# A change to a kernel

A Trainium2 kernel in raw Bass. Each change is traced through the code before it is run; then its result is given, and at the end why.

## The inputs

The reference program's inputs, by name, type and shape:

~~~text
x: float32 [8, 128, 256]
ctx_2048: float32 [8, 128, 256]
L0_attn_wq: float32 [256, 2048]
L0_attn_wk: float32 [256, 2048]
L0_attn_wv: float32 [256, 2048]
L0_attn_conv_q: float32 [4, 2048]
L0_attn_conv_k: float32 [4, 2048]
L0_attn_conv_v: float32 [4, 2048]
L0_attn_wfa: float32 [256, 128]
L0_attn_wfb: float32 [128, 16]
L0_attn_wb: float32 [256, 16]
L0_attn_wga: float32 [256, 128]
L0_attn_wgb: float32 [128, 2048]
L0_attn_a_log: float32 [16]
L0_attn_dt_bias: float32 [16]
L0_attn_o_norm_w: float32 [128]
L0_attn_wo: float32 [2048, 256]
L0_attn_ln1_w: float32 [256]
L0_attn_ln2_w: float32 [256]
L0_attn_w_gate: float32 [256, 1024]
L0_attn_w_up: float32 [256, 1024]
L0_attn_w_down: float32 [1024, 256]
L0_xattn_gamma: float32 []
L0_ffn_w_router: float32 [64, 256]
L0_ffn_w_gate: float32 [64, 256, 192]
L0_ffn_w_up: float32 [64, 256, 192]
L0_ffn_w_down: float32 [64, 192, 256]
L0_ffn_w_sh_gate: float32 [256, 192]
L0_ffn_w_sh_up: float32 [256, 192]
L0_ffn_w_sh_down: float32 [192, 256]
~~~

## The kernel

This version passes the check below. Parts that the changes do not touch are left out, as marked.

~~~python
from contextlib import ExitStack
import concourse.bass as bass
from concourse import mybir
ACT = mybir.ActivationFunctionType
ALU = mybir.AluOpType
F32 = mybir.dt.float32
BF16 = mybir.dt.bfloat16
F16 = mybir.dt.float16
U32 = mybir.dt.uint32
AX_X = mybir.AxisListType.X
P = 128
B = 8
D = 256
KD = D // P
TOK = B * P
H = 16
HALF = TOK // 2
I1 = 1024
NI = I1 // P
XH = 8
XD = P // XH
E = 64
K4 = 4
C = 32
ROW = D + E
SLOTS = E * C
I2 = 192
IH = I2 // 2
GRP = P // C
NG = E // GRP
RING = 7
XG = 4
QB = 32
NQ = P // QB
LOGQ = 5
CONST = {}
# ... lines 37 to 42 left out
NCONST = _at
HT_CONV, HT_G, HT_SB, HT = 0, 12, 12 + B, 12 + 2 * B
def constant_table(np):
# ... lines 46 to 49 left out
    def put(name, v):
        a, b = CONST[name]
        t[:, a:b] = v
# ... lines 53 to 61 left out
    put("ones", 1.0)
    put("iota", np.arange(E).reshape(NG, GRP).T.reshape(1, E))
    put("ranks", np.arange(C)[None, :])
    put("token", r + 1 + P * np.arange(B)[None, :])
# ... lines 66 to 68 left out
def need(eng, sem, count):
    if not isinstance(count, int) or count > 0:
        eng.wait_ge(sem, count)
def clear_semaphores(nc, sems):
    numbers = sorted(s.num for s in sems)
    runs, start = [], 0
    for i in range(1, len(numbers) + 1):
        if i == len(numbers) or numbers[i] != numbers[i - 1] + 1:
            runs.append(range(numbers[start], numbers[i - 1] + 1))
            start = i
    with nc.Block() as block:
        @block.sync
        def _(sp):
            for run in runs:
                sp.sem_clear(run)
class Room:
    def __init__(self, arena, start):
        self.arena, self.at = arena, start
# ... lines 87 to 100 left out
def halves(v):
    return v.rearrange("p b t -> p (b t)")
def build_prepare(nc, a, fixed, room, ps):
# ... lines 104 to 121 left out
    def const(name):
        return consts[:, CONST[name][0]:CONST[name][1]]
# ... lines 124 to 129 left out
    with ExitStack() as ctx:
        def sem(name):
            made.append(ctx.enter_context(nc.semaphore(name)))
            return made[-1]
# ... lines 134 to 141 left out
        def _(sp):
# ... lines 143 to 150 left out
            sp.dma_start(dtb, a["dt_bias"].partition_broadcast(P)).then_inc(w_in, 16)
            with nc.allow_non_contiguous_dma(reason="256 single weights, feature on partition"):
                for k in range(KD):
                    sp.dma_start(ln1[:, k:k + 1], a["ln1_w"].rearrange("(k p o) -> k p o", p=P, o=1)[k]).then_inc(w_in, 16)
            sp.dma_start(fixed["onw"], a["o_norm_w"].rearrange("(p o) -> p o", o=1)).then_inc(w_in, 16)
        W_ALL = 16 * 12
# ... lines 157 to 252 left out
def build_delta(nc, a, fixed, room, ps, wo, wo_in):
    consts, hT, lowg, heads, o_all = fixed["consts"], fixed["hT"], fixed["lowg"], fixed["heads"], fixed["o_all"]
    onw, mhalf = fixed["onw"], fixed["mhalf"]
    HB = B // 2
    SB = P // 2
    STEPS = 2
    def const(name):
        return consts[:, CONST[name][0]:CONST[name][1]]
    def half_words(*shape):
        n = 1
        for s in shape:
            n *= s
        v = room.take(n // 2).bitcast(F16)
        return v.rearrange("p (a b) -> p a b", b=shape[-1]) if len(shape) == 2 else v
# ... lines 267 to 298 left out
    def over_b(v, n):
        return v.unsqueeze(1).broadcast_to([P, B, n])
    def bank(v, n):
        return v[:, n * HB:(n + 1) * HB, :]
    def cols(v, n):
        return halves(v)[:, n * HALF:(n + 1) * HALF]
    made = []
    with ExitStack() as ctx:
        def sem(name):
            made.append(ctx.enter_context(nc.semaphore(name)))
            return made[-1]
        def sem2(name):
            return [sem(f"{name}{n}") for n in range(2)]
# ... lines 312 to 334 left out
        def all_bodies(body):
            for h in range(-1, H + 2):
                body(h, h % 2, h < H - 1, 0 <= h < H, 0 < h <= H, h > 1)
        @block.sync
        def _(sp):
            def load(dst, name, x, arrived):
                sp.dma_start(dst, a[name].rearrange("(k p) (h c) -> h p k c", p=P, c=P)[x]).then_inc(arrived, 16)
            def load_gate(x):
                sp.dma_start(wg, a["wgb"].rearrange("p (h c) -> h p c", c=P)[x]).then_inc(wg_in, 16)
            def more(x):
                return not isinstance(x, int) or x < H
# ... lines 346 to 375 left out
            def project(dst, w, n):
                for k in range(KD):
                    last = nc.tensor.matmul(cols(dst, n), w[:, k, :], hT[:, k, n * HALF:(n + 1) * HALF],
                                            start=(k == 0), stop=(k == KD - 1))
                return last
            def each(dst, lhs, rhs, some=range(B)):
                for b in some:
                    last = nc.tensor.matmul(dst[:, b, :], lhs(b), rhs(b), start=True, stop=True)
                return last
            def transposed(dst, src, some=range(B)):
                for b in some:
                    last = nc.tensor.transpose(dst[:, b, :], src(b), ident)
                return last
            def tiles(dst, lhs, rhs):
                for b in range(B):
                    for q in range(NQ):
                        s = slice(q * QB, (q + 1) * QB)
                        last = nc.tensor.matmul(dst[s, b, :], lhs[s, b, :], rhs[s, b, :], start=True, stop=True,
                                                tile_position=(q * QB, q * QB))
                return last
            def pairs(dst, dq, lhs, rhs, lq):
                for b in range(B):
                    for q in (0, 2):
                        i, o = slice((lq + q) * QB, (lq + q + 1) * QB), slice((dq + q) * QB, (dq + q + 1) * QB)
                        last = nc.tensor.matmul(dst[o, b, :], lhs[i, b, :], rhs[i, b, :], start=True, stop=True,
                                                tile_position=((lq + q) * QB, (dq + q) * QB))
                return last
# ... lines 403 to 405 left out
                def qk():
                    need(pe, gsilu_made, h - 1)
                    pe.wait_ge(qsilu_made, h + 1)
                    each(pb, lambda b: kp[:, b, :], lambda b: conv_q[:, b, :]).then_inc(qk_done, 1)
                def k_proj():
                    pe.wait_ge(wk_in, 16 * f + 16)
                    need(pe, lt_made, f)
                    project(pa, wk, 0)
                    project(pa, wk, 1).then_inc(kproj_done, 1)
                def q_proj(n):
                    if n == 0:
                        pe.wait_ge(wq_in, 16 * f + 16)
                        need(pe, pt_made, f)
                    last = project(pb, wq, n)
                    if n == 1:
                        last.then_inc(qproj_done, 1)
                def v_proj(n):
                    if n == 0:
                        pe.wait_ge(wv_in, 16 * h + 16)
                        if front:
                            pe.wait_ge(kconv_made, 3 * f + 3)
                        else:
                            pe.wait_ge(lt_made, h + 1)
                    last = project(pa, wv, n)
                    if n == 1:
                        last.then_inc(vproj_done, 1)
                def gate_proj(n):
                    if n == 0:
                        pe.wait_ge(wg_in, 16 * s + 16)
                        if front:
                            pe.wait_ge(kp_made, f + 1)
                        elif middle:
                            pe.wait_ge(pt_made, h + 1)
                        else:
                            need(pe, gsilu_made, s)
                    last = nc.tensor.matmul(cols(pb, n), wg, lowg[:, n * HALF:(n + 1) * HALF], start=True, stop=True)
                    if n == 1:
                        last.then_inc(gproj_done, 1)
                def cx(k):
                    if k == 1:
                        pe.wait_ge(ltc_made, h + 1)
                        need(pe, z6_made, h)
                    pe.wait_ge(x_made, 5 * h + k)
                    pe.nop(nofuse=True)
                    tiles(yc, ltc, xc).then_inc(cx_done, 1)
                def dz(k):
                    pe.wait_ge(yx_made, 5 * h + k)
                    pe.nop(nofuse=True)
                    tiles(dzc, yx, zc).then_inc(dz_done, 1)
                def turn_half(src, n, done):
                    for b in range(HB):
                        last = nc.tensor.transpose(turned[:, b, :], src[:, n * HB + b, :], ident)
                    last.then_inc(done, 1)
                def k_T(n):
                    if n == 0:
                        pe.wait_ge(ksilu_made, f + 1)
                        need(pe, qsum_made, 2 * f)
                    else:
                        pe.wait_ge(ksum_made, 2 * f + 1)
                    turn_half(conv_k, n, kT_done)
                def q_T(n):
                    if n == 0:
                        pe.wait_ge(qsilu_made, f + 1)
                        pe.wait_ge(ksum_made, 2 * f + 2)
                    else:
                        pe.wait_ge(qsum_made, 2 * f + 1)
                    turn_half(conv_q, n, qT_done)
                def rk_rows():
                    pe.wait_ge(rk_made, f + 1)
                    pe.wait_ge(qconv_made, 3 * f + 3)
                    transposed(pb, lambda b: rk[:, b:b + 1].broadcast_to([P, P])).then_inc(rkrep_done, 1)
                def v_T():
                    pe.wait_ge(vsilu_made, h + 1)
                    transposed(pa, lambda b: conv_v[:, b, :]).then_inc(vt_done, 1)
                def decay():
                    pe.wait_ge(gm_made, f + 1)
                    if middle:
                        pe.wait_ge(vp_made, h + 1)
                    else:
                        pe.wait_ge(kconv_made, 3 * f + 3)
                    for n in range(2):
                        last = nc.tensor.matmul(cols(pa, n), const("strict"), cols(gm, n), start=True, stop=True)
                    last.then_inc(diff_done, 1)
                def kk():
                    pe.wait_ge(kp_made, f + 1)
                    pe.wait_ge(dec_made, f + 1)
                    each(pa, lambda b: kp[:, b, :], lambda b: kp[:, b, :]).then_inc(kk_done, 1)
                def some(n):
                    return range(n * HB, (n + 1) * HB)
                def xr(n):
                    pe.wait_ge(z6_made, s + 1)
                    pe.wait_ge(v16_made, s + 1)
                    need(pe, head_made[n], s)
                    each(pd, lambda b: z7[other][:, b, :], lambda b: v16[:, b, :], some(n)).then_inc(xr_done[n], 1)
                def lu(step, n):
                    pe.wait_ge(u_made[n], 3 * s + step + 1)
                    each(pd, lambda b: lt[other][:, b, :], lambda b: u[:, b, :], some(n)).then_inc(lu_done[n], 1)
                def correct(step, n):
                    pe.wait_ge(r_made[n], 2 * s + step + 1)
                    each(pd, lambda b: z7[other][:, b, :], lambda b: r16[:, b, :], some(n)).then_inc(xr_done[n], 1)
                def outputs(n):
                    pe.wait_ge(u_made[n], 3 * s + 3)
                    each(pd, lambda b: pt[other][:, b, :], lambda b: u[:, b, :], some(n)).then_inc(o_done[n], 1)
                def o_T(n):
                    pe.wait_ge(ot_made[n], t + 1)
                    transposed(pd, lambda b: ot[:, b, :], some(n)).then_inc(ott_done[n], 1)
# ... lines 512 to 604 left out
            def squares(n, t):
                act.wait_ge(o_done[n], t + 1)
                for b in range(n * HB, (n + 1) * HB):
                    last = nc.scalar.activation(ot[:, b, :], pd[:, b, :], ACT.Square, accum_out=o_sum[:, b:b + 1])
                last.then_inc(osum_made[n], 1)
# ... lines 610 to 612 left out
                def u_copy(n):
                    act.wait_ge(xr_done[n], 3 * s + 1)
                    need(act, o_done[n], s)
                    nc.scalar.activation(bank(u, n), bank(pd, n), ACT.Copy).then_inc(u_made[n], 1)
                def squares_of(sums, done, made, freed, n):
                    act.wait_ge(done, 2 * f + n + 1)
                    if n == 0:
                        need(act, freed[0], freed[1])
                    for b in range(HB):
                        last = nc.scalar.activation(scrap[:, n * HB + b, :], turned[:, b, :], ACT.Square,
                                                    accum_out=sums[:, n * HB + b:n * HB + b + 1])
                    last.then_inc(made, 1)
                def k_squares(n):
                    squares_of(k_sum, kT_done, ksum_made, (rk_made, f), n)
                def q_squares(n):
                    squares_of(q_sum, qT_done, qsum_made, (rq_step, 4 * f), n)
# ... lines 629 to 705 left out
            def tap(conv, src, taps, tap0_made, conv_made, x, shift):
                if shift == 1:
                    dve.wait_ge(tap0_made, x + 1)
                else:
                    dve.wait_ge(conv_made, 3 * x + shift - 1)
                nc.vector.scalar_tensor_tensor(conv[:, :, shift:], src[:, :, :P - shift], taps[:, 3 - shift:4 - shift],
                                               conv[:, :, shift:], ALU.mult, ALU.add).then_inc(conv_made, 1)
# ... lines 713 to 715 left out
                def k_tap(shift):
                    tap(conv_k, pa, small[other][:, 4:8], ktap0_made, kconv_made, f, shift)
                def q_tap(shift):
                    tap(conv_q, pb, small[other][:, 0:4], qtap0_made, qconv_made, f, shift)
                def v_tap(shift):
                    tap(conv_v, pa, small[par][:, 8:12], vtap0_made, vconv_made, h, shift)
                def to_x(k):
                    dve.wait_ge(z_step, 6 * h + k + 1)
                    nc.vector.transpose(xc.rearrange("p b j -> p (b j)"), zc.rearrange("p b j -> p (b j)")).then_inc(x_made, 1)
                def level(k):
                    dve.wait_ge(cx_done, 5 * h + k)
                    nc.vector.tensor_tensor(yx, yc, over_b(const("ylevel")[:, (k - 1) * QB:k * QB], QB), ALU.mult).then_inc(yx_made, 1)
                def update(k):
                    dve.wait_ge(dz_done, 5 * h + k)
                    nc.vector.tensor_tensor(zc, zc, dzc, ALU.subtract).then_inc(z_step, 1)
                    to_x(k + 1)
                def normed(n):
                    if n == 0:
                        dve.wait_ge(ro_made, t + 1)
                    nc.vector.tensor_tensor(bank(ot, n), bank(pd, n), ro[:, n * HB:(n + 1) * HB].unsqueeze(2).broadcast_to([P, HB, P]),
                                            ALU.mult).then_inc(ot_made[n], 1)
                def head(n):
                    dve.wait_ge(ott_done[n], t + 1)
                    if n == 0:
                        dve.wait_ge(gsilu_made, t + 1)
                    nc.vector.scalar_tensor_tensor(o_all[:, t, n * HALF:(n + 1) * HALF], cols(pd, n), onw, cols(gates[par], n),
                                                   ALU.mult, ALU.mult).then_inc(head_made[n], 1)
                def residual(step, n):
                    dve.wait_ge(lu_done[n], 2 * s + step + 1)
                    dve.wait_ge(rest_made[n], 2 * s + step + 1)
                    nc.vector.tensor_tensor(bank(r16, n), bank(rest, n), bank(pd, n), ALU.subtract).then_inc(r_made[n], 1)
                def corrected(step, n):
                    dve.wait_ge(xr_done[n], 3 * s + step + 2)
                    nc.vector.tensor_tensor(bank(u, n), bank(u, n), bank(pd, n), ALU.add).then_inc(u_made[n], 1)
# ... lines 750 to 850 left out
                def leave(step, n):
                    pool.wait_ge(u_made[n], 3 * s + step + 1)
                    nc.gpsimd.tensor_tensor(bank(rest, n), bank(vp[other], n), bank(u, n), ALU.subtract).then_inc(rest_made[n], 1)
# ... lines 854 to 898 left out
                    nc.gpsimd.tensor_tensor(gm, dec, over_b(const("before"), P), ALU.mult).then_inc(strict_made, 1)
# ... lines 900 to 915 left out
def build_mlp(nc, a, fixed, room, ps, wo, wo_in):
# ... lines 917 to 931 left out
    with ExitStack() as ctx:
        def sem(name):
            return ctx.enter_context(nc.semaphore(name))
# ... lines 935 to 941 left out
        def _(sp):
            sp.dma_start(w_gate, a["w_gate"].rearrange("(k p) n -> p k n", p=P)).then_inc(w_in, 16)
            sp.dma_start(w_up, a["w_up"].rearrange("(k p) n -> p k n", p=P)).then_inc(w_in, 16)
            sp.dma_start(w_down, a["w_down"].rearrange("(c p) n -> p c n", p=P)).then_inc(w_in, 16)
            sp.dma_start(xr, a["x"].rearrange("b t d -> t b d")).then_inc(x_in, 16)
            with nc.allow_non_contiguous_dma(reason="256 single weights, feature on partition"):
                for k in range(KD):
                    sp.dma_start(ln2[:, k:k + 1], a["ln2_w"].rearrange("(k p o) -> k p o", p=P, o=1)[k]).then_inc(x_in, 16)
        def tok_cols(b):
            return ps[:, b * D:(b + 1) * D]
        def gate_ps(c):
            return ps[:, (c % 2) * 2 * TOK:(c % 2) * 2 * TOK + TOK]
        def up_ps(c):
            return ps[:, (c % 2) * 2 * TOK + TOK:(c % 2) * 2 * TOK + 2 * TOK]
# ... lines 956 to 1025 left out
        def _(pool):
            pool.wait_ge(ms_made, B)
            nc.gpsimd.tensor_scalar(tmp, ms, 1.0 / D, 1e-6, ALU.mult, ALU.add).then_inc(pool_step, 1)
            pool.wait_ge(pool_step, 1)
            nc.gpsimd.tensor_tensor(rms, tmp, fixed["mhalf"].broadcast_to([P, B]), ALU.pow).then_inc(rms_made, 1)
            pool.wait_ge(x_in, 48)
            nc.gpsimd.tensor_tensor(xr, xr, xa, ALU.add).then_inc(xr_made, 1)
def layernorm_stats(nc, dve, pool_like, x, stats, mv, done, step):
    for b in range(B):
        nc.vector.bn_stats(stats[:, b, :], x[:, b, :]).then_inc(step, 1)
    for b in range(B):
        dve.wait_ge(step, b + 1)
        nc.vector.bn_aggr(mv[:, b, :], stats[:, b, :]).then_inc(done, 1)
def gate_up_loads(sp, a, ring, g, slot, arrived):
    wgu = ring["wgu"][slot]
    for j, name in enumerate(("e_gate", "e_up")):
        sp.dma_start(wgu[:, j].rearrange("p e k n -> p e (k n)"),
                     a[name].rearrange("(g e) (p k) n -> g p e (k n)", e=GRP, k=KD)[g]).then_inc(arrived, 16)
def down_load(sp, a, ring, g, slot, arrived):
    wd = ring["wd"][slot]
    sp.dma_start(wd[0:IH].rearrange("p e c n -> p e (c n)"),
                 a["e_down"].rearrange("(g e) (p c) n -> g p e (c n)", e=GRP, c=2)[g]).then_inc(arrived, 16)
LOADS = 3 * 16
def build_cross(nc, a, fixed, room, ps, ring, ring_in):
# ... lines 1050 to 1052 left out
    NJ = XH // 2
# ... lines 1054 to 1066 left out
    def bank(i):
        return ps[:, i * HALF:(i + 1) * HALF]
# ... lines 1069 to 1071 left out
    NU = NJ * 2
    with ExitStack() as ctx:
        def sem(name):
            return ctx.enter_context(nc.semaphore(name))
# ... lines 1076 to 1081 left out
        def ctx_in(b):
            return cb_in[0] if isinstance(b, int) and b < 2 else cb_in[1]
        def sequences(eng, body):
            body(0, 0, False)
            body(1, 1, False)
            with eng.Fori(1, B // 2 - 1) as i:
                body(i * 2, 0, False)
                body(i * 2 + 1, 1, False)
            body(B - 2, 0, False)
            body(B - 1, 1, True)
        @block.sync
        def _(sp):
            sp.dma_start(gam, a["gamma"].partition_broadcast(P)).then_inc(gam_in, 16)
            rows = a["ctx"].rearrange("b p l -> p b l")
            sp.dma_start(cb[:, 0:2, :], rows[:, 0:2, :]).then_inc(cb_in[0], 16)
            sp.dma_start(cb[:, 2:B, :], rows[:, 2:B, :]).then_inc(cb_in[1], 16)
            for g in range(RING):
                gate_up_loads(sp, a, ring, g, g, ring_in[g])
                down_load(sp, a, ring, g, g, ring_in[g])
# ... lines 1101 to 1129 left out
            def scores(b, par, un):
                j, q = un // 2, un % 2
                need(pe, exp_made, NU * b + un - 1)
                nc.tensor.matmul(bank(un % 2), yb[par][:, q * P:(q + 1) * P],
                                 cm[par][:, 2 * j:2 * j + 2, :].rearrange("p o l -> p (o l)"),
                                 start=True, stop=True).then_inc(s_done, 1)
            def ctx_T(b, par):
                pe.wait_ge(ctx_in(b), 16)
                need(pe, cT_made, b)
                for l in range(2):
                    last = nc.tensor.transpose(bank(5)[:, l * P:(l + 1) * P], cb[:, b, l * P:(l + 1) * P], ident)
                last.then_inc(cT_done, 1)
            def transposes(b, un):
                pe.wait_ge(exp_made, NU * b + un + 1)
                need(pe, pT_made, NU * b + un - 1)
                for o in range(2):
                    for l in range(2):
                        last = nc.tensor.transpose(bank(2 + un % 2)[:, (2 * o + l) * P:(2 * o + l + 1) * P],
                                                   pr[un % 2][:, o, l * P:(l + 1) * P], ident)
                last.then_inc(pT_done, 1)
            def values(b, par, un):
                j, q = un // 2, un % 2
                pe.wait_ge(pT_made, NU * b + un + 1)
                if un == 0:
                    pe.wait_ge(cT_made, b + 1)
                    need(pe, ret_made, b)
                for o in range(2):
                    for l in range(2):
                        last = nc.tensor.matmul(res_ps[:, q, 2 * j + o, :], prT[un % 2][:, o, l, :], cT[par][:, l, 2 * j + o, :],
                                                start=(l == 0), stop=(l == 1))
                last.then_inc(res_done, 1)
            def result_T(b):
                pe.wait_ge(ret_made, b + 1)
                need(pe, x2_made, b)
                for q in range(2):
                    last = nc.tensor.transpose(rT_ps[:, q * P:(q + 1) * P], ret[:, q].rearrange("p h c -> p (h c)"), ident)
                last.then_inc(rT_done, 1)
            def start(b, par):
                pe.wait_ge(yb_made, b + 1)
                pe.wait_ge(cm_made, 2 * b + 2)
# ... lines 1170 to 1203 left out
            def maxima(b, un):
                dve.wait_ge(s_done, NU * b + un + 1)
                need(dve, exp_made, NU * b + un - 1)
                nc.vector.tensor_reduce(nmax[:, un % 2, :], bank(un % 2).rearrange("p (o l) -> p o l", o=2), AX_X, ALU.max,
                                        negate=True).then_inc(max_made, 1)
            def copy_T(b, un):
                dve.wait_ge(pT_done, NU * b + un + 1)
                need(dve, res_done, NU * b + un - 1)
                nc.vector.tensor_copy(prT[un % 2].rearrange("p o l q -> p (o l q)"), bank(2 + un % 2)).then_inc(pT_made, 1)
            def copy_ctx(b, par):
                dve.wait_ge(cT_done, b + 1)
                if not (isinstance(b, int) and b < 2):
                    dve.wait_ge(res_done, NU * b - NU)
                dve.wait_ge(ones_made, 2)
                nc.vector.tensor_copy(cT[par][:, :, :, 0:XD], cT_ps).then_inc(cT_made, 1)
            def divide(b):
                dve.wait_ge(res_done, NU * b + NU)
                need(dve, rT_done, b)
                nc.vector.reciprocal(rec, res_ps[:, :, :, XD:XD + 1]).then_inc(rec_made, 1)
                dve.wait_ge(rec_made, b + 1)
                nc.vector.tensor_tensor(ret, res_ps[:, :, :, 0:XD], rec.broadcast_to([P, 2, XH, XD]), ALU.mult).then_inc(ret_made, 1)
            def add(b):
                dve.wait_ge(rT_done, b + 1)
                nc.vector.scalar_tensor_tensor(x1[:, b, :], rT_ps, gam, x1[:, b, :], ALU.mult, ALU.add).then_inc(x2_made, 1)
            def body(b, par, last_one):
                started = not (isinstance(b, int) and b == 0)
                for un in range(NU):
                    copy_T(b, un)
                    if un + 2 < NU:
                        maxima(b, un + 2)
                    elif not last_one:
                        maxima(b + 1, un + 2 - NU)
                    if un == 0 and started:
                        divide(b - 1)
                    if un == 2 and started:
                        add(b - 1)
                    if un == NU // 2 and not last_one:
                        copy_ctx(b + 1, 1 - par)
            copy_ctx(0, 0)
            maxima(0, 0)
            maxima(0, 1)
            sequences(dve, body)
            divide(B - 1)
            add(B - 1)
        @block.scalar
        def _(act):
            def body(b, par):
                for un in range(NU):
                    act.wait_ge(max_made, NU * b + un + 1)
                    need(act, pT_done, NU * b + un - 1)
                    for o in range(2):
                        last = nc.scalar.activation(pr[un % 2][:, o, :], bank(un % 2)[:, o * D:(o + 1) * D], ACT.Exp,
                                                    bias=nmax[:, un % 2, o:o + 1])
                    last.then_inc(exp_made, 1)
            body(0, 0)
            body(1, 1)
            with act.Fori(1, B // 2) as i:
                body(i * 2, 0)
                body(i * 2 + 1, 1)
def build_experts(nc, a, fixed, room, ps, scratch, ring, ring_in, out):
    consts, x2, mhalf = fixed["consts"], fixed["x1"], fixed["mhalf"]
    def const(name):
        return consts[:, CONST[name][0]:CONST[name][1]]
    ident, quarter = const("ident"), const("quarter")
    idf32, idx = fixed["idf"], fixed["idx"]
    xfT, total = fixed["xfT"], fixed["acc"]
    PARTS = 3
    EH = E // 2
    xg = room.take(NG, ROW)
    early = Room(room.arena, room.at - NG * ROW)
    xf = early.take(B, D)
    oh = [early.take(B, EH).bitcast(F16) for _ in range(K4)]
    who = [early.take(B, EH).bitcast(F16) for _ in range(K4)]
    m2 = [early.take(B, EH).bitcast(F16) for _ in range(2)]
    tmp = [early.take(B, EH).bitcast(F16) for _ in range(2)]
    assert early.at <= room.at
    wr = Room(room.arena, early.at - B * EH).take(D)
    tokens = room.take(TOK // 2).bitcast(F16)
    early = Room(room.arena, room.at)
    xT = [room.take(KD, P) for _ in range(2)]
    sg = [room.take(I2) for _ in range(2)]
    gu = [room.take(I2) for _ in range(2)]
    guT = [room.take(2, P) for _ in range(2)]
    wsg, wsu = early.take(KD, I2), early.take(KD, I2)
    wfull = early.take(B, E)
    ohp = [early.take(B, C // 2).bitcast(F16) for _ in range(K4)]
    assert early.at <= room.at
    early = Room(room.arena, room.at)
    yw, yr = [room.take(D) for _ in range(2)], [room.take(D) for _ in range(2)]
    yp = [room.take(PARTS, D // 2).bitcast(BF16) for _ in range(2)]
    back = [room.take(TOK // 2).bitcast(BF16) for _ in range(2)]
    smT = early.take(2, TOK)
    wsd = early.take(2, D)
    assert early.at <= room.at
    wsel = [room.take(GRP) for _ in range(2)]
    wslot = room.take(NG)
    wrT = room.take(KD, E)
    stats, mv = room.take(B, 6), room.take(B, 2)
    r1, r2 = room.take(B), room.take(B)
    top = room.take(B, 8)
    choice = room.take(B, 8).bitcast(U32)
    cf = room.take(B, K4 // 2).bitcast(F16)
    ex = room.take(B, K4)
    sm = room.take(B, 1)
    mb = room.take(B, EH).bitcast(F16)
    pps16 = room.take(B, EH).bitcast(F16)
    ones16, before16 = room.take(P // 2).bitcast(F16), room.take(P // 2).bitcast(F16)
    iota16, ranks16 = room.take(EH).bitcast(F16), room.take(C // 2).bitcast(F16)
    pos = room.take(K4, B // 2).bitcast(F16)
    def bank(i):
        return ps[:, i * HALF:(i + 1) * HALF]
    hps = ps[:, 0:2 * TOK].rearrange("p (b k t) -> p b k t", b=B, k=KD)
    wps = bank(4)[:, 0:KD * E].rearrange("p (k e) -> p k e", k=KD)
    lps = bank(5).rearrange("p (b e) -> p b e", b=B)
    pps = bank(6).rearrange("p (b e) -> p b e", b=B)
    tps = bank(7)[:, 0:NG]
    acc = ps[:, 4 * HALF:8 * HALF].rearrange("p (b d) -> p b d", b=B)
    def two_banks(i):
        return ps[:, i * HALF:(i + 2) * HALF]
    sh_gate_ps, sh_up_ps = [two_banks(0), two_banks(4)], [two_banks(2), two_banks(0)]
    with ExitStack() as ctx:
        def sem(name):
            return ctx.enter_context(nc.semaphore(name))
        wr_in, ws_in, tokens_in, rows_out = sem("wr_in"), sem("ws_in"), sem("tokens_in"), sem("rows_out")
        stat_step, stat_made, r_step, xf_made = sem("rstat_step"), sem("rstat_made"), sem("rr_step"), sem("xf_made")
        wrT_done, wrT_made, xfT_done, xfT_made, lg_done = sem("wrT_done"), sem("wrT_made"), sem("xfT_done"), sem("xfT_made"), sem("lg_done")
        cvt, step, ex_in, ex_made = sem("f16_made"), sem("route_step"), sem("ex_in"), sem("rexp_made")
        wexp_in, wexp_made, wfull_made = sem("wexp_in"), sem("wexp_made"), sem("wfull_made")
        oh_made, m_made, pos_done, pps_made = sem("one_hot_made"), sem("choice_made"), sem("pos_done"), sem("pps_made")
        who_made, ohp_made, table_done, idx_made = sem("who_made"), sem("ohp_made"), sem("table_done"), sem("idx_made")
        sh_gate_done, sh_up_done, sh_sg_made, sh_m_made = sem("sh_gate_done"), sem("sh_up_done"), sem("sh_sg_made"), sem("sh_m_made")
        xg_in = [sem(f"xg_in{i}") for i in range(NG)]
        xT_done, xT_made, gu_done, sg_made, gu_made = sem("xT_done"), sem("xT_made"), sem("gu_done"), sem("esg_made"), sem("gu_made")
        guT_done, guT_made, y_done = sem("guT_done"), sem("guT_made"), sem("y_done")
        wsel_made, w_made, yw_made, y1_made, yr_made, y2_made, y3_made = (
            sem("wsel_made"), sem("w_made"), sem("yw_made"), sem("y1_made"), sem("yr_made"), sem("y2_made"), sem("y3_made"))
        back_made, acc_done, total_made, out_done = sem("back_made"), sem("acc_done"), sem("total_made"), sem("out_done")
        block = ctx.enter_context(nc.Block())
        rows = scratch["rows"][1:TOK + 1].rearrange("(b t) c -> t b c", t=P)
        @block.sync
        def _(sp):
            sp.dma_start(wr[0:E], a["w_router"]).then_inc(wr_in, 16)
            for dst, name in ((wsg, "sh_gate"), (wsu, "sh_up")):
                sp.dma_start(dst, a[name].rearrange("(k p) n -> p k n", p=P)).then_inc(ws_in, 16)
            sp.dma_start(wsd[0:IH], a["sh_down"].rearrange("(c p) n -> p c n", p=IH)).then_inc(ws_in, 16)
            sp.dma_start(scratch["rows"][0:1], a["empty"]).then_inc(rows_out, 16)
            sp.dma_start(tokens, a["tokens"].partition_broadcast(P)).then_inc(tokens_in, 16)
            sp.wait_ge(xf_made, B)
            sp.dma_start(rows[:, :, 0:D], xf).then_inc(rows_out, 16)
            sp.wait_ge(wfull_made, 1)
            with nc.allow_non_contiguous_dma(reason="64 weights per token"):
                sp.dma_start(rows[:, :, D:ROW], wfull).then_inc(rows_out, 16)
            for g in range(RING, NG):
                slot = g % RING
                sp.wait_ge(gu_done, g - RING + 1)
                gate_up_loads(sp, a, ring, g, slot, ring_in[slot])
                sp.wait_ge(y_done, g - RING + 1)
                down_load(sp, a, ring, g, slot, ring_in[slot])
        @block.tensor
        def _(pe):
            def shared(c, w, dst, some, done):
                for n in some:
                    for k in range(KD):
                        last = nc.tensor.matmul(dst[0:IH, n * HALF:(n + 1) * HALF], w[:, k, c * IH:(c + 1) * IH],
                                                xfT[:, k, n * HALF:(n + 1) * HALF], start=(k == 0), stop=(k == KD - 1))
                if 1 in some:
                    last.then_inc(done, 1)
            pe.wait_ge(wr_in, 16)
            for k in range(KD):
                last = nc.tensor.transpose(wps[:, k, :], wr[0:E, k * P:(k + 1) * P], ident[0:E, 0:E])
            last.then_inc(wrT_done, 1)
            for b in range(B):
                pe.wait_ge(xf_made, b + 1)
                for k in range(KD):
                    last = nc.tensor.transpose(hps[:, b, k, :], xf[:, b, k * P:(k + 1) * P], ident)
                if b % 2:
                    last.then_inc(xfT_done, 1)
            pe.wait_ge(wrT_made, 1)
            for b in range(B):
                if b % 2 == 0:
                    pe.wait_ge(xfT_made, b // 2 + 1)
                for k in range(KD):
                    last = nc.tensor.matmul(lps[:, b, :], xfT[:, k, b * P:(b + 1) * P], wrT[:, k, :],
                                            start=(k == 0), stop=(k == KD - 1))
            last.then_inc(lg_done, 1)
            pe.wait_ge(ws_in, 48)
            shared(0, wsg, sh_gate_ps[0], (0, 1), sh_gate_done)
            shared(0, wsu, sh_up_ps[0], (0, 1), sh_up_done)
            pe.wait_ge(m_made, 1)
            pe.wait_ge(cvt, 2)
            for b in range(B):
                for b2 in range(b + 1):
                    last = nc.tensor.matmul(pps[:, b, :], before16 if b2 == b else ones16, mb[:, b2, :],
                                            start=(b2 == 0), stop=(b2 == b))
            last.then_inc(pos_done, 1)
            pe.wait_ge(wexp_in, 1)
            shared(1, wsg, sh_gate_ps[1], (0, 1), sh_gate_done)
            pe.wait_ge(sh_sg_made, 1)
            shared(1, wsu, sh_up_ps[1], (0, 1), sh_up_done)
            pe.wait_ge(who_made, K4)
            for j in range(K4):
                pe.wait_ge(ohp_made, j + 1)
                for b in range(B):
                    for q in range(GRP):
                        last = nc.tensor.matmul(tps[q * C:(q + 1) * C], ohp[j][:, b, :],
                                                who[j].rearrange("p b (q g) -> p b q g", q=GRP)[:, b, q, :],
                                                start=(j == 0 and b == 0), stop=(j == K4 - 1 and b == B - 1), tile_position=(0, q * C))
            last.then_inc(table_done, 1)
            pe.wait_ge(sh_m_made, 2)
            pe.wait_ge(idx_made, 2)
            for b in range(B):
                for c in range(2):
                    nc.tensor.matmul(acc[:, b, :], smT[0:IH, c, b * P:(b + 1) * P], wsd[0:IH, c, :],
                                     start=(c == 0 and b % 2 == 0), stop=False)
            def tokens_T(g):
                pe.wait_ge(xg_in[g], 16)
                need(pe, xT_made, g)
                for k in range(KD):
                    last = nc.tensor.transpose(bank(0)[:, k * P:(k + 1) * P],
                                               xg[:, g, 0:D].rearrange("p (c k) -> p k c", k=KD)[:, k, :], ident)
                last.then_inc(xT_done, 1)
            def gate_up(g):
                s = g % RING
                pe.wait_ge(xT_made, g + 1)
                pe.wait_ge(ring_in[s], LOADS * turn(g, RING))
                need(pe, gu_made, g)
                for e in range(GRP):
                    for k in range(KD):
                        last = nc.tensor.matmul(bank(1)[e * C:(e + 1) * C, 0:2 * I2].rearrange("p (j n) -> p j n", j=2),
                                                xT[g % 2][:, k, e * C:(e + 1) * C], ring["wgu"][s][:, :, e, k, :],
                                                start=(k == 0), stop=(k == KD - 1))
                last.then_inc(gu_done, 1)
            def hidden_T(g):
                pe.wait_ge(gu_made, g + 1)
                need(pe, guT_made, g)
                for c in range(2):
                    last = nc.tensor.transpose(bank(2)[0:IH, c * P:(c + 1) * P],
                                               gu[g % 2].rearrange("p (i c) -> p c i", c=2)[:, c, :], ident)
                last.then_inc(guT_done, 1)
            def down(g):
                s = g % RING
                pe.wait_ge(guT_made, g + 1)
                need(pe, yw_made, g)
                need(pe, y1_made, g)
                for e in range(GRP):
                    for c in range(2):
                        last = nc.tensor.matmul(bank(3)[e * C:(e + 1) * C, 0:D], guT[g % 2][0:IH, c, e * C:(e + 1) * C],
                                                ring["wd"][s][0:IH, e, c, :], start=(c == 0), stop=(c == 1))
                last.then_inc(y_done, 1)
            def combine(g, some):
                if some[0] == 0:
                    pe.wait_ge(back_made, g + 1)
                    pe.wait_ge(y3_made, g + 1)
                for b in some:
                    for p in range(PARTS):
                        last = nc.tensor.matmul(acc[:, b, :], back[g % 2][:, b * P:(b + 1) * P], yp[g % 2][:, p, :],
                                                start=False, stop=(g == NG - 1 and p == PARTS - 1 and b % 2 == 1))
                    if g == NG - 1 and b % 2:
                        last.then_inc(acc_done, 1)
                if g < NG - 1 and some[-1] == B - 1:
                    last.then_inc(acc_done, 1)
            tokens_T(0)
            gate_up(0)
            for g in range(NG):
                if g + 1 < NG:
                    tokens_T(g + 1)
                hidden_T(g)
                if g + 1 < NG:
                    gate_up(g + 1)
                if g:
                    combine(g - 1, (0, 1, 2, 3))
                down(g)
                if g:
                    combine(g - 1, (4, 5, 6, 7))
            combine(NG - 1, tuple(range(B)))
        @block.scalar
        def _(act):
            nc.scalar.activation(ones16, const("ones"), ACT.Copy).then_inc(cvt, 1)
            nc.scalar.activation(before16, const("before"), ACT.Copy).then_inc(cvt, 1)
            nc.scalar.activation(iota16, const("iota"), ACT.Copy).then_inc(cvt, 1)
            nc.scalar.activation(ranks16, const("ranks"), ACT.Copy).then_inc(cvt, 1)
            act.wait_ge(wrT_done, 1)
            nc.scalar.activation(wrT, wps, ACT.Copy).then_inc(wrT_made, 1)
            for i in range(B // 2):
                act.wait_ge(xfT_done, i + 1)
                nc.scalar.activation(xfT[:, :, 2 * i * P:2 * (i + 1) * P].rearrange("p k (b t) -> p b k t", b=2),
                                     hps[:, 2 * i:2 * i + 2], ACT.Copy).then_inc(xfT_made, 1)
            act.wait_ge(wexp_in, 1)
            nc.scalar.activation(wfull, wfull, ACT.Exp).then_inc(wexp_made, 1)
            act.wait_ge(ex_in, 1)
            nc.scalar.activation(ex, ex, ACT.Exp).then_inc(ex_made, 1)
            act.wait_ge(sh_gate_done, 1)
            nc.scalar.activation(smT[0:IH, 0, :], sh_gate_ps[0][0:IH], ACT.Silu).then_inc(sh_sg_made, 1)
            act.wait_ge(pos_done, 1)
            nc.scalar.activation(pps16, pps, ACT.Copy).then_inc(pps_made, 1)
            act.wait_ge(sh_gate_done, 2)
            nc.scalar.activation(smT[0:IH, 1, :], sh_gate_ps[1][0:IH], ACT.Silu).then_inc(sh_sg_made, 1)
            def gate(g):
                act.wait_ge(gu_done, g + 1)
                need(act, gu_made, g - 1)
                nc.scalar.activation(sg[g % 2], bank(1)[:, 0:I2], ACT.Silu).then_inc(sg_made, 1)
            gate(0)
            for g in range(NG):
                if g + 1 < NG:
                    gate(g + 1)
                act.wait_ge(y_done, g + 1)
                act.wait_ge(w_made, g + 1)
                need(act, y3_made, g - 1)
                nc.scalar.activation(yw[g % 2], bank(3)[:, 0:D], ACT.Copy, scale=wslot[:, g:g + 1]).then_inc(yw_made, 1)
                need(act, acc_done, g - 1)
                nc.scalar.activation(yp[g % 2][:, 0, :], bank(3)[:, 0:D], ACT.Copy, scale=wslot[:, g:g + 1]).then_inc(y1_made, 1)
                act.wait_ge(yr_made, g + 1)
                nc.scalar.activation(yp[g % 2][:, 1, :], yr[g % 2], ACT.Copy).then_inc(y2_made, 1)
            for b in range(0, B, 2):
                act.wait_ge(total_made, b // 2 + 1)
                act.dma_start(out.rearrange("b t d -> t b d")[:, b:b + 2, :], total[:, b:b + 2, :]).then_inc(out_done, 16)
            act.wait_ge(out_done, 16 * (B // 2))
        @block.vector
        def _(dve):
            n = [0]
            def then(ins):
                n[0] += 1
                ins.then_inc(step, 1)
                dve.wait_ge(step, n[0])
            layernorm_stats(nc, dve, None, x2, stats, mv, stat_made, stat_step)
            dve.wait_ge(r_step, 2)
            for b in range(B):
                nc.vector.tensor_scalar(xf[:, b, :], x2[:, b, :], mv[:, b, 0:1], r2[:, b:b + 1],
                                        ALU.subtract, ALU.mult).then_inc(xf_made, 1)
            dve.wait_ge(lg_done, 1)
            for b in range(B):
                last = nc.vector.max(top[:, b, :], lps[:, b, :])
            then(last)
            nc.vector.tensor_tensor(ex, top[:, :, 0:K4], top[:, :, 0:1].broadcast_to([P, B, K4]), ALU.subtract).then_inc(ex_in, 1)
            for b in range(B):
                last = nc.vector.max_index(choice[:, b, :], top[:, b, :], lps[:, b, :])
            then(last)
            then(nc.vector.tensor_copy(cf, choice[:, :, 0:K4]))
            nc.vector.tensor_tensor(wfull, lps, top[:, :, 0:1].broadcast_to([P, B, E]), ALU.subtract).then_inc(wexp_in, 1)
            dve.wait_ge(cvt, 4)
            for j in range(K4):
                nc.vector.tensor_tensor(oh[j], iota16.unsqueeze(1).broadcast_to([P, B, E]),
                                        cf[:, :, j:j + 1].broadcast_to([P, B, E]), ALU.is_equal).then_inc(oh_made, 1)
            dve.wait_ge(oh_made, 2)
            nc.vector.tensor_tensor(m2[0], oh[0], oh[1], ALU.add)
            dve.wait_ge(oh_made, 4)
            then(nc.vector.tensor_tensor(m2[1], oh[2], oh[3], ALU.add))
            nc.vector.tensor_tensor(mb, m2[0], m2[1], ALU.add).then_inc(m_made, 1)
            dve.wait_ge(ex_made, 1)
            then(nc.vector.tensor_reduce(sm.rearrange("p b o -> p (b o)"), ex, AX_X, ALU.add))
            then(nc.vector.reciprocal(sm, sm))
            dve.wait_ge(wexp_made, 1)
            nc.vector.tensor_tensor(wfull, wfull, sm.broadcast_to([P, B, E]), ALU.mult).then_inc(wfull_made, 1)
            for j in range(K4):
                nc.vector.tensor_tensor(who[j], oh[j], const("token").unsqueeze(2).broadcast_to([P, B, E]), ALU.mult).then_inc(who_made, 1)
            dve.wait_ge(pps_made, 1)
            for j in range(K4):
                then(nc.vector.tensor_tensor(tmp[j % 2], oh[j], pps16, ALU.mult))
                with nc.allow_low_precision("whole numbers up to 1024"):
                    then(nc.vector.tensor_reduce(pos[:, j, :], tmp[j % 2], AX_X, ALU.add))
                nc.vector.tensor_tensor(ohp[j], ranks16.unsqueeze(1).broadcast_to([P, B, C]),
                                        pos[:, j, :].unsqueeze(2).broadcast_to([P, B, C]), ALU.is_equal).then_inc(ohp_made, 1)
            def sh_product(c):
                dve.wait_ge(sh_sg_made, c + 1)
                dve.wait_ge(sh_up_done, c + 1)
                nc.vector.tensor_tensor(smT[0:IH, c, :], smT[0:IH, c, :], sh_up_ps[c][0:IH], ALU.mult).then_inc(sh_m_made, 1)
            sh_product(0)
            dve.wait_ge(table_done, 1)
            nc.vector.tensor_copy(idx, tps).then_inc(idx_made, 1)
            nc.vector.tensor_copy(idf32, tps).then_inc(idx_made, 1)
            sh_product(1)
            def token_copy(g):
                dve.wait_ge(xT_done, g + 1)
                need(dve, gu_done, g - 1)
                nc.vector.tensor_copy(xT[g % 2].rearrange("p k c -> p (k c)"), bank(0)[:, 0:D]).then_inc(xT_made, 1)
            def weights(g):
                nc.vector.tensor_tensor(wsel[g % 2], xg[:, g, D + GRP * g:D + GRP * (g + 1)], quarter, ALU.mult).then_inc(wsel_made, 1)
                dve.wait_ge(wsel_made, g + 1)
                nc.vector.tensor_reduce(wslot[:, g:g + 1], wsel[g % 2], AX_X, ALU.add).then_inc(w_made, 1)
            def hidden(g):
                dve.wait_ge(sg_made, g + 1)
                need(dve, guT_done, g - 1)
                nc.vector.tensor_tensor(gu[g % 2], sg[g % 2], bank(1)[:, I2:2 * I2], ALU.mult).then_inc(gu_made, 1)
            token_copy(0)
            weights(0)
            hidden(0)
            dve.wait_ge(tokens_in, 16)
            for g in range(NG):
                if g + 1 < NG:
                    token_copy(g + 1)
                    weights(g + 1)
                dve.wait_ge(guT_done, g + 1)
                need(dve, y_done, g - 1)
                nc.vector.tensor_copy(guT[g % 2][0:IH].rearrange("p c n -> p (c n)"), bank(2)[0:IH, 0:2 * P]).then_inc(guT_made, 1)
                need(dve, acc_done, g - 1)
                nc.vector.tensor_scalar(back[g % 2], tokens, idf32[:, g:g + 1], None, ALU.is_equal).then_inc(back_made, 1)
                if g + 1 < NG:
                    hidden(g + 1)
                dve.wait_ge(yw_made, g + 1)
                dve.wait_ge(y1_made, g + 1)
                need(dve, y2_made, g - 1)
                nc.vector.tensor_tensor(yr[g % 2], yw[g % 2], yp[g % 2][:, 0, :], ALU.subtract).then_inc(yr_made, 1)
                dve.wait_ge(y2_made, g + 1)
                nc.vector.tensor_tensor(yp[g % 2][:, 2, :], yr[g % 2], yp[g % 2][:, 1, :], ALU.subtract).then_inc(y3_made, 1)
            for i in range(B // 2):
                dve.wait_ge(acc_done, NG + i)
                nc.vector.tensor_tensor(total[:, 2 * i:2 * i + 2, :], x2[:, 2 * i:2 * i + 2, :], acc[:, 2 * i:2 * i + 2, :],
                                        ALU.add).then_inc(total_made, 1)
        @block.gpsimd
        def _(pool):
            pool.wait_ge(stat_made, B)
            nc.gpsimd.tensor_scalar(r1, mv[:, :, 1], 1e-5, None, ALU.add).then_inc(r_step, 1)
            pool.wait_ge(r_step, 1)
            nc.gpsimd.tensor_tensor(r2, r1, mhalf.broadcast_to([P, B]), ALU.pow).then_inc(r_step, 1)
            pool.wait_ge(idx_made, 2)
            pool.wait_ge(rows_out, 48)
            for g in range(NG):
                nc.gpsimd.indirect_dma_start(xg[:, g, :], None, scratch["rows"], bass.IndirectOffsetOnAxis(idx[:, g:g + 1], 0),
                                             bounds_check=TOK, oob_is_err=True).then_inc(xg_in[g], 16)
def turn(g, n):
    return g // n + 1
NAMES = {
    "x": "x", "ctx": "ctx_2048", "wq": "L0_attn_wq", "wk": "L0_attn_wk", "wv": "L0_attn_wv", "conv_q": "L0_attn_conv_q",
    "conv_k": "L0_attn_conv_k", "conv_v": "L0_attn_conv_v", "wfa": "L0_attn_wfa", "wfb": "L0_attn_wfb", "wb": "L0_attn_wb",
    "wga": "L0_attn_wga", "wgb": "L0_attn_wgb", "a_log": "L0_attn_a_log", "dt_bias": "L0_attn_dt_bias",
    "o_norm_w": "L0_attn_o_norm_w", "wo": "L0_attn_wo", "ln1_w": "L0_attn_ln1_w", "ln2_w": "L0_attn_ln2_w",
    "w_gate": "L0_attn_w_gate", "w_up": "L0_attn_w_up", "w_down": "L0_attn_w_down", "gamma": "L0_xattn_gamma",
    "w_router": "L0_ffn_w_router", "e_gate": "L0_ffn_w_gate", "e_up": "L0_ffn_w_up", "e_down": "L0_ffn_w_down",
    "sh_gate": "L0_ffn_w_sh_gate", "sh_up": "L0_ffn_w_sh_up", "sh_down": "L0_ffn_w_sh_down",
}
ARENA = 53200
def decoder_kernel(nc, a, out, scratch):
    with ExitStack() as ctx:
        arena = ctx.enter_context(nc.sbuf_tensor("arena", [P, ARENA], F32))
        psum = ctx.enter_context(nc.psum_tensor("psum", [P, 8 * HALF], F32))
        wo_in = ctx.enter_context(nc.semaphore("wo_in"))
        ring_in = [ctx.enter_context(nc.semaphore(f"ring_in{i}")) for i in range(RING)]
        ps = psum[:, :]
        base = Room(arena, 0)
        fixed = {"consts": base.take(NCONST), "mhalf": base.take(1), "onw": base.take(1), "x0": base.take(B, D)}
        low = base.at
        fixed["hT"] = base.take(KD, TOK)
        fixed["lowg"] = base.take(TOK)
        fixed["heads"] = base.take(H, HT)
        after_prepare = base.at
        prep = Room(arena, after_prepare)
        clear_semaphores(nc, build_prepare(nc, a, fixed, prep, ps))
        fixed["o_all"] = base.take(H, TOK)
        split = (KD + 1) * TOK // D
        wo = [Room(arena, low).take(split, D), Room(arena, ARENA - (H - split) * D).take(H - split, D)]
        clear_semaphores(nc, build_delta(nc, a, fixed, base, ps, wo, wo_in))
        assert base.at <= ARENA - (H - split) * D
        fixed["x1"] = Room(arena, low).take(B, D)
        build_mlp(nc, a, fixed, Room(arena, after_prepare + H * TOK), ps, wo, wo_in)
        rest = Room(arena, low + B * D)
        ring = {"wgu": [], "wd": []}
        for _ in range(RING):
            ring["wgu"].append(rest.take(2, GRP, KD, I2))
            ring["wd"].append(rest.take(GRP, 2, D))
        fixed["idf"] = rest.take(NG)
        fixed["idx"] = rest.take(NG).bitcast(U32)
        fixed["xfT"] = Room(arena, low - B * D).take(KD, TOK)
        fixed["acc"] = Room(arena, low - B * D).take(B, D)
        fixed["ctx"] = Room(arena, low - B * D).take(B, D)
        build_cross(nc, a, fixed, Room(arena, rest.at), ps, ring, ring_in)
        build_experts(nc, a, fixed, Room(arena, rest.at), ps, scratch, ring, ring_in, out)
def kernel(**inputs):
    import numpy as np
    import concourse.bacc as bacc
    from concourse.bass_utils import run_bass_kernel_spmd
    nc = bacc.Bacc("TRN2", target_bir_lowering=False, num_devices=1)
    arrays, a = {}, {}
    for name, full in NAMES.items():
        v = np.ascontiguousarray(inputs[full])
        if v.ndim == 0:
            v = v.reshape(1)
        arrays["in_" + name] = v
    arrays["in_consts"] = constant_table(np)
    arrays["in_tokens"] = np.arange(1, TOK + 1).astype(np.float16)
    arrays["in_empty"] = np.zeros((1, ROW), np.float32)
    for key, v in arrays.items():
        a[key[3:]] = nc.dram_tensor(key, v.shape, mybir.dt.from_np(v.dtype), kind="ExternalInput").ap()
    out = nc.dram_tensor("out", (B, P, D), F32, kind="ExternalOutput").ap()
    scratch = {"rows": nc.dram_tensor("rows", (TOK + 1, ROW), F32, kind="Internal").ap()}
    decoder_kernel(nc, a, out, scratch)
    got = run_bass_kernel_spmd(nc, [arrays], core_ids=[0])
    return got.results[0]["out"]
~~~

## The check

Each version is built for the chip and then run in the instruction-level simulator with its race detector on. The run must end, and the outputs must be finite and agree with the reference within bounds. A version can fail by a data race, a semaphore race, a deadlock, NaN or inf, wrong values, a read of memory that it has not written, or a refusal by the build. The simulator fills memory that was never written with NaN and refuses most reads of bytes that still belong to an earlier tile. The race detector takes semaphore waits and drains, with what follows from them, as order. Queue order serves between TensorE's matmuls and transposes, except in the row-tile case below; on another engine it does not order a compute instruction's write after an earlier compute instruction's read, whatever the distance. It also counts as data races, when nothing orders them, two engines on one PSUM bank and 32-partition quadrant, reads included; two matmuls from different row tiles of one tiling mode into one bank and quadrant; and two Pool instructions in which different Q7 cores both read or both write the same 16 partitions, the cores being counted from each operand's start partition. A wait on an engine's compute instruction covers its earlier compute instructions. Most reads of SBUF or PSUM bytes last written under another tensor's name are refused, padding included.

## Change 1, to the kernel above

~~~diff
--- before.py
+++ after.py
@@ -1409,10 +1409,9 @@
                                                 who[j].rearrange("p b (q g) -> p b q g", q=GRP)[:, b, q, :],
                                                 start=(j == 0 and b == 0), stop=(j == K4 - 1 and b == B - 1), tile_position=(0, q * C))
             last.then_inc(table_done, 1)
-            pe.wait_ge(sh_m_made, 2)
-            pe.wait_ge(idx_made, 2)
-            for b in range(B):
-                for c in range(2):
+            def shared_down(c):
+                pe.wait_ge(sh_m_made, c + 1)
+                for b in range(B):
                     nc.tensor.matmul(acc[:, b, :], smT[0:IH, c, b * P:(b + 1) * P], wsd[0:IH, c, :],
                                      start=(c == 0 and b % 2 == 0), stop=False)
             def tokens_T(g):
@@ -1462,16 +1461,22 @@
                         last.then_inc(acc_done, 1)
                 if g < NG - 1 and some[-1] == B - 1:
                     last.then_inc(acc_done, 1)
+            pe.wait_ge(idx_made, 2)
+            pe.wait_ge(sh_sg_made, 2)
+            shared_down(0)
+            pe.wait_ge(sh_m_made, 2)
             tokens_T(0)
             gate_up(0)
+            tokens_T(1)
+            shared_down(1)
             for g in range(NG):
-                if g + 1 < NG:
-                    tokens_T(g + 1)
                 hidden_T(g)
                 if g + 1 < NG:
                     gate_up(g + 1)
                 if g:
                     combine(g - 1, (0, 1, 2, 3))
+                if g + 2 < NG:
+                    tokens_T(g + 2)
                 down(g)
                 if g:
                     combine(g - 1, (4, 5, 6, 7))
@@ -1587,11 +1592,10 @@
             token_copy(0)
             weights(0)
             hidden(0)
+            token_copy(1)
+            weights(1)
             dve.wait_ge(tokens_in, 16)
             for g in range(NG):
-                if g + 1 < NG:
-                    token_copy(g + 1)
-                    weights(g + 1)
                 dve.wait_ge(guT_done, g + 1)
                 need(dve, y_done, g - 1)
                 nc.vector.tensor_copy(guT[g % 2][0:IH].rearrange("p c n -> p (c n)"), bank(2)[0:IH, 0:2 * P]).then_inc(guT_made, 1)
@@ -1599,6 +1603,9 @@
                 nc.vector.tensor_scalar(back[g % 2], tokens, idf32[:, g:g + 1], None, ALU.is_equal).then_inc(back_made, 1)
                 if g + 1 < NG:
                     hidden(g + 1)
+                if g + 2 < NG:
+                    token_copy(g + 2)
+                    weights(g + 2)
                 dve.wait_ge(yw_made, g + 1)
                 dve.wait_ge(y1_made, g + 1)
                 need(dve, y2_made, g - 1)
~~~

### Trace

1. The diff, hunk by hunk.
 - PE: the block of 16 shared-down matmuls, behind `sh_m_made` 2 and `idx_made` 2, becomes `shared_down(c)`, eight matmuls per c into `acc` (banks 4-7), behind `sh_m_made` c+1.
 - PE prologue: `idx_made` 2, `sh_sg_made` 2, `shared_down(0)`, `sh_m_made` 2, `tokens_T(0)`, `gate_up(0)`, `tokens_T(1)`, `shared_down(1)`. In the loop `tokens_T(g+1)` at the top becomes `tokens_T(g+2)` before `down(g)`. Bank 0, `xT_done`.
 - DVE prologue: `token_copy(1)` and `weights(1)` added; the loop-top pair is removed.
 - DVE loop: `token_copy(g+2)`, `weights(g+2)` after `hidden(g+1)`. `xT`, `wsel`, `wslot`.

2. Who still uses banks 4-7 when `shared_down(0)` starts? Bank 4-5: `sh_gate_ps[1]` is read by the ACT Silu that makes `sh_sg_made` 2; PE waits for 2. Bank 6: `pps` is read by ACT's `pps16` copy, before that Silu, so the same wait covers it. Bank 7: `tps` is read by the two copies with `idx_made`; PE waits for 2. `lps` in bank 5 and `wps` in bank 4 were read earlier on those two engines. DVE may be in `sh_product(1)`, reading `sh_up_ps[1]`, banks 0-1. No bank is shared.

3. Operands of `shared_down(0)`: `smT[0:IH, 0]` is final after `sh_product(0)`, `sh_m_made` 1. `sh_product(1)` writes `smT[:,1]`, words 1024-2047, disjoint from 0-1023. `wsd` arrived behind `ws_in` 48, which PE passed earlier.

4. Does splitting c break accumulation? Two b share a bank (256 fp32 each). For c=0, b=0 starts and clears the bank's bits, b=1 has start False and overwrites on clear bits. For c=1 nothing starts, so all eight add. The Trainium skill's PSUM page says `first_mm` clears the whole bank × quadrants written and a matmul without it overwrites where clear; the output spans all 128 partitions. Each start precedes both columns' partial sums in its bank. Between the two halves only banks 0 and 1 receive starts or transposes. All contractions here begin at row 0, so there are no different row tiles.

5. `tokens_T(0)` writes bank 0 and `gate_up(0)` bank 1, where `sh_product(1)` read. `pe.wait_ge(sh_m_made, 2)` stands just before them. Closed.

6. The late `shared_down(1)` reads buffers that alias others. From the common start: yw 0-511, yr 512-1023, yp 1024-1791, back[0] 1792-2303, back[1] 2304-2815; `smT` 0-2047, `wsd` 2048-2559. Can `back[0]` or `yw[0]` be written first? DVE writes `back[0]` after `guT_done` 1, made by `hidden_T(0)`, which PE issues after `shared_down(1)`; a wait on an engine's compute instruction covers its earlier compute instructions. ACT writes `yw[0]` after `y_done` 1, later still; yp and yr follow. DVE's own use of `smT[:,1]` is covered through `sh_m_made` 2 on PE, then `guT_done`. Closed.

7. The earlier-region aliases: xT 0-511, sg 512-895, gu 896-1279, guT 1280-1791 over wsg/wsu 0-767, wfull 768-1279, ohp 1280-1791. PE reads of wsg, wsu and ohp precede `tokens_T(0)`. `wfull`'s DMA read is finished by `rows_out` 48, which Pool waits for before any gather; `xg_in[0]` carries that to PE, then DVE and ACT. xT[1] is now written a little earlier, by `token_copy(1)` after `xT_done` 2, still behind all this.

8. xT and bank 0 reuse. `tokens_T(1)` needs `xT_made` 1: `token_copy(0)` read bank 0. `token_copy(1)` needs `gu_done` 0, a fresh slot. At g=0, `tokens_T(2)` needs `xT_made` 2, and `token_copy(2)` waits `xT_done` 3 and `gu_done` 1, so `gate_up(0)` is finished with xT[0]. At g=7, `tokens_T(9)` needs `xT_made` 9 and `token_copy(9)` needs `gu_done` 8, that is `gate_up(7)`, last reader of xT[1]. At g=13 both reach 15; g=14 and 15 add none. Sixteen of each in all.

9. `weights`: xg[:, g+2] is present because `token_copy(g+2)` waited on `xT_done` g+3, behind `xg_in`. `wsel[0]` is rewritten by `weights(2)` after the reduce of `weights(0)` read it. Queue order alone does not order that on DVE. The wait `wsel_made` 2 in `weights(1)` is on an instruction issued after that reduce, so it covers the read. The same holds at each later index. `wslot` columns are distinct and ACT waits `w_made` g+1.

10. Can the new order deadlock? Prologue: `tokens_T(0)` → `token_copy(0)` → `gate_up(0)` → `gate(0)` → `hidden(0)`. PE goes on to `tokens_T(1)` needing only `xg_in[1]` and `xT_made` 1, and DVE's `token_copy(1)` follows. Trip 0: `hidden_T(0)` needs `gu_made` 1; `gate_up(1)` needs `xT_made` 2 and `gu_made` 1, both in DVE's prologue. `gate(1)` then frees `hidden(1)`; DVE waits `xT_done` 3, given by `tokens_T(2)`, which stands before `down(0)` and needs nothing later. `down(0)` needs `guT_made` 1, already issued; ACT makes yw and DVE continues.

11. Middle trip g=7. `combine(6)` waits `back_made` 7 and `y3_made` 7, from DVE trip 6, whose y3 needs `y2_made` 7, behind `y_done` 7 from `down(6)`; done. DVE trip 7: `back` needs `acc_done` 6, the end of `combine(5)`, after `down(6)` and free of waits. `hidden(8)` needs `gate(8)`, from `gate_up(8)`, before the combine. `tokens_T(9)` follows the combine's first half, whose inputs come from trip 6. `token_copy(9)` depends on no `down(7)`. No cycle. Slot loads: `gate_up(8)` needs ring slot 1's second load, released by `gu_done` 2 and `y_done` 2, long met.
 Last trip: `hidden_T(15)` needs `gu_made` 16 from DVE trip 14; `combine(14)`, `down(15)`, then `combine(15)` feeds `acc_done` 16 to 19, matching NG + i.

12. Bank 1: `gate_up(g+1)` waits `gu_made` g+1, and hidden(g) itself waited on the Silu, so both readers are out. Banks 2 and 3 keep `guT_made` and `yw_made`/`y1_made`. `idf32`, read by `back(0)` on DVE, is covered because PE waited `idx_made` 2 before `guT_done` 1. Each altered semaphore has increments from one engine, so no alternative increments can meet a wait. No allocation changes.

13. Forecast: no fault is found. The riskiest new access is `shared_down(1)` reading `smT` and `wsd` among the first group's work, over bytes of `back[0]`, `back[1]` and `yp`; `dve.wait_ge(guT_done, g + 1)` and `act.wait_ge(y_done, g + 1)` close it. The early `shared_down(0)` is closed by `sh_sg_made` 2 and `idx_made` 2. The version should pass.

Verdict before the run: it passes the check (chance of passing: 94 in 100).

### Result

The version passed the check. It also gave the right result on a Trainium2 chip.

## Why change 1 passed

A near version failed with a data race:

~~~text
PsumBankConflict: PSUM bank conflict (core 0): PE WRITE(psum) and the earlier Activation READ(psum) both use PSUM bank 4, partitions 0-31, and nothing orders them: the earlier instruction is Activation instruction #938 and engine PE is only synchronized with Activation instructions through #937.
Prior Instruction I-15749 : ACT Activation wait:S[sh_gate_done]>=2 out=[dt.float32@arena_set+49494:[[53200, 96], [1, 1024]]] in=[dt.float32@psum_set+2048:[[4096, 96], [1, 1024]], 0, 1, 0] func=ActivationFunctionType.Silu  update:S[sh_sg_made]++1
[cut]
~~~

From that version to this one:

~~~diff
--- before.py
+++ after.py
@@ -1463,4 +1463,5 @@
                     last.then_inc(acc_done, 1)
             pe.wait_ge(idx_made, 2)
+            pe.wait_ge(sh_sg_made, 2)
             shared_down(0)
             pe.wait_ge(sh_m_made, 2)
~~~

The easiest place to break is `shared_down(0)`. Its first matmul writes `acc` in bank 4, where `sh_gate_ps[1]` lay, and ACT reads banks 4-5 there for the second Silu. In the kernel before the change, `pe.wait_ge(sh_m_made, 2)` stood in front of every write of `acc`. `sh_product(1)` waits for `sh_sg_made` 2 before it gives that second increment, so the Silu had ended.

The change asks only for `sh_m_made` 1 before c=0, which comes from `sh_product(0)` and does not cover the second Silu. `idx_made` 2 does not cover it either: its chain goes back through `ohp_made` and `pps_made` to the ACT copy of `pps`, one instruction before that Silu. The near version's message shows this gap: ACT #938 is the Silu waiting for `sh_gate_done` 2, with input at psum element 2048, the start of bank 4, and PE is synchronized only through #937.

The one added line, `pe.wait_ge(sh_sg_made, 2)`, supplies the order, and by covering earlier ACT work it also covers the `pps` read. `idx_made` 2 covers `tps` in bank 7. The rule comes from the check and the message, and the Trainium skill's PSUM page also calls two engines on one bank and quadrant at once an error.

The trace in hindsight. The forecast was right, and step 2 decided it: it named `sh_gate_ps[1]` in banks 4-5, the Silu that makes `sh_sg_made` 2, and the PE wait for it. The near version's message confirms that this pair is real. Recounted: `smT` 0-2047 and `wsd` 2048-2559 against `back[0]` at 1792-2303; `acc_done` 16 to 19 at the end; slot 1's second load for `gate_up(8)`. The pass agrees with steps 8 to 11 on the earlier token copies, `wsel` reuse and absence of deadlock.

To carry over. When a wait for the last product is split so that part of the work may start sooner, list every reader of the PSUM banks that the early part writes and check that the weaker count still covers each one, on every engine.
